# Graph network: edge messages, edge attention, gated update, two graph convolutions

A Trainium2 kernel in raw Bass, and a series of changes to it. Each change is traced through the code, then its result is given.

The kernel handles edges in tiles of 128, and one-hot matmuls on the tensor engine select node rows and sum edge values per destination block into `acc`. It runs through a send phase, a take phase, per-block dense phases (`n1`, `n2`, `n3`) and an edge softmax in groups of 16 tiles. The scalar engine copies transposes out of PSUM and evaluates the exponentials and gates, the vector engine builds the one-hots, adds the sums and normalises, and the DMA queues load and store the rows. The scalar, tensor and vector engines each run their own software pipeline, built by `staged` or `piped`, over small rings of buffers and PSUM banks. Explicit semaphore counts order producers, consumers and the reuse of each slot, and `Link` orders dependent operations on one engine.

## The inputs

The reference program's inputs, by name, type and shape:

~~~text
x: float32 [3125, 256]
src: int32 [53125]
dst: int32 [53125]
edge_attr_8: float32 [53125, 8]
edge_type_16: int32 [53125]
edge_weight: float32 [53125]
L0_gnn_W: float32 [256, 256]
L0_gnn_b: float32 [256]
L1_gnn_Wq: float32 [256, 256]
L1_gnn_Wk: float32 [256, 256]
L1_gnn_Wv: float32 [256, 256]
L1_gnn_Wo: float32 [256, 256]
L2_gnn_relvectors: float32 [16, 256]
L2_gnn_w_ih: float32 [768, 256]
L2_gnn_w_hh: float32 [768, 256]
L2_gnn_b_ih: float32 [768]
L2_gnn_b_hh: float32 [768]
L3_gnn_W1: float32 [256, 128]
L3_gnn_b1: float32 [128]
L3_gnn_W2: float32 [128, 64]
L3_gnn_b2: float32 [64]
L3_gnn_fc1_w: float32 [64, 128]
L3_gnn_fc1_b: float32 [128]
L3_gnn_fc2_w: float32 [128, 256]
L3_gnn_fc2_b: float32 [256]
~~~

## The kernel

This version passes the check below. Parts that the changes do not touch are left out, as marked.

~~~python
from contextlib import ExitStack
import concourse.bass as bass
from concourse import mybir
F32 = mybir.dt.float32
I32 = mybir.dt.int32
BF16 = mybir.dt.bfloat16
F16 = mybir.dt.float16
ALU = mybir.AluOpType
ACT = mybir.ActivationFunctionType
AX = mybir.AxisListType
ET = mybir.EngineType
P = 128
EPS = 1e-5
BIG = float(2**100)
RECW = 13
R_SRC, R_DST, R_TYPE, R_W, R_POS, R_BIAS = 0, 1, 2, 3, 4, 5
U = 8
GR = 16
PR = 4
WIN = 4
AHEAD = WIN * U
GRP = 16
GT = 5
GW = GT * P
GH = GW // 2
CH = 32
CUT = 3 * P
SLOTS = 4
NA = 6
class Link:
    def __init__(self, eng, sem, done=0, turn=None, per_turn=0):
        self.eng, self.sem, self.done, self.turn, self.per_turn, self.n = eng, sem, done, turn, per_turn, 0
# ... lines 33 to 39 left out
    def put(self, ins):
        self.n += 1
        ins.then_inc(self.sem, 1)
    def join(self):
        self.eng.wait_ge(self.sem, self.done + self.n)
    def end(self):
        assert self.turn is None or self.n == self.per_turn, (self.n, self.per_turn)
class Step:
    def __init__(self, base, off):
        self.base, self.off = base, off
    def __mul__(self, k):
        return Step(self.base * k, self.off * k)
    def __add__(self, k):
        return self.base + (self.off + k)
    def __sub__(self, k):
        return self + -k
def ds(start, n):
    return bass.ds(start.base + start.off if isinstance(start, Step) else start, n)
def column(ap, t, width=1, first=0, n=1):
    if isinstance(t, int):
        return ap[:, t * width + first:t * width + first + n]
    return ap[:, t.off * width + first:][:, bass.ds(t.base * width, n)]
def staged(eng, steps, size, *stages, tail=0):
    most = max(lead for lead, _ in stages)
    turns = (steps - most) // size - tail
    def peeled(begin, end):
        for t in range(begin, end):
            for lead, stage in stages:
                if 0 <= t + lead < steps:
                    stage(t + lead, (t + lead) % size, (t + lead) // size)
    peeled(-most, 0)
    with eng.Fori(0, turns) as i:
        for u in range(size):
            for lead, stage in stages:
                v = u + lead
                stage(Step(i * size, v), v % size, Step(i, v // size))
    peeled(turns * size, steps)
def piped(steps, *stages, size=2):
    for t in range(-max(lead for lead, _ in stages), steps):
        for lead, stage in stages:
            if 0 <= t + lead < steps:
                stage(t + lead, (t + lead) % size, (t + lead) // size)
def gnn_kernel(nc, x, src, dst, edge_attr, edge_type, edge_weight, w0, b0, wq, wk, wv, wo, rel,
               w_ih, w_hh, b_ih, b_hh, w1, b1, w2, b2, fc1_w, fc1_b, fc2_w, fc2_b, out, debug=None):
    N, D = x.shape
    E, H = edge_attr.shape
    NREL = rel.shape[0]
    D1, D2, DF = w1.shape[1], w2.shape[1], fc1_w.shape[1]
    DH = D // H
    NB = -(-N // P)
    NLAST = N - (NB - 1) * P
    EC = E // P
    EREST = E - EC * P
    T = -(-(-(-E // P) + NB - 1) // GRP) * GRP
    TT = -(-(-(-E // P) + NB - 1) // U) * U
    LAST = TT - (T - GRP)
    assert 0 < LAST <= GRP and T - TT < CH - 16
    NG = NB // GT
    NK = NB * NG
# ... lines 99 to 102 left out
    SCALE = float(DH) ** 0.5
    assert D == 256 and H * GRP == P and EREST < P
    tab_rec = nc.dram_tensor("tab_rec", (E + P, RECW), I32, kind="Internal").ap()
    MW = D + 2
    tab_m = nc.dram_tensor("tab_m", (E + P, MW), F32, kind="Internal").ap()
    tab_k = nc.dram_tensor("tab_k", (NB * P, D), F32, kind="Internal").ap()
    tab_v = nc.dram_tensor("tab_v", (NB * P, D), F32, kind="Internal").ap()
    tab_c = nc.dram_tensor("tab_c", (NK, 1), F32, kind="Internal").ap()
    tab_A = nc.dram_tensor("tab_A", (NG, NB, P, GW), F32, kind="Internal").ap()
    with ExitStack() as ctx:
        def sb(name, shape, dt=F32):
            return ctx.enter_context(nc.sbuf_tensor(name, shape, dt))
        def sem(name):
            return ctx.enter_context(nc.semaphore(name))
        X = sb("X", [P, NB * D])
        ACCW = D + H + NREL
        acc = sb("acc", [P, NB * ACCW])
        Q = sb("Q", [P, NB * D])
        S = sb("S", [P, T * H])
# ... lines 122 to 125 left out
        NWT = 10 + 2 * (3 * D // P)
        WT = sb("WT", [P, 2, NWT * P])
# ... lines 128 to 131 left out
        REL = sb("REL", [NREL, D])
        BO = {"ih": 0, "hh": 0, "b0": 0, "fc2": D, "fc1": 2 * D, "b1": 2 * D + DF, "b2": 0}
        BP = {"ih": 0, "hh": 1, "b0": 2, "fc2": 2, "fc1": 2, "b1": 2, "b2": 3}
# ... lines 135 to 143 left out
        G = sb("G", [P, GR, D + NREL])
        Gf = G[:, :, :].rearrange("p r n -> p (r n)")
        AB = Gf[:, 0:NA * GW].rearrange("p (r n) -> p r n", n=GW)
        BH = (EC + 1) // 2
# ... lines 148 to 154 left out
        WW = D + H + NREL
# ... lines 156 to 192 left out
        A = sb("A", [P, D])
        AT = sb("AT", [P, 2, P])
        XS = sb("XS", [P, D])
        XT = sb("XT", [P, 2, P])
        Y = sb("Y", [P, D])
        KV = sb("KV", [P, 2 * D])
        off = sb("off", [P, 4, 4])
        XT2 = oh[:, 0:2, :]
        sums = workf[:, 0:NB * H].rearrange("p (b h) -> p b h", h=H)
        TG = work[:, 1, 0:D]
        RT = acc[:, 0:2 * NB * P].rearrange("p (c n) -> p c n", c=2)
        cT = recf[0:NREL, 0:NB * P]
        n4b = recf[:, NB * P:NB * P + 2 * GW].rearrange("p (r n) -> p r n", r=2)
        n5b = recf[0:D2, NB * P + 2 * GW:NB * P + 4 * GW].rearrange("p (r n) -> p r n", r=2)
        assert NB * P + 4 * GW <= T * RECW and D2 + D1 <= D
        DB = S[:, 0:NB * P]
        W12 = KV[0:D2, 0:D]
        BB = KV[:, D:2 * D]
        FCT = A[:, 0:D2]
        FCB = A[:, P:2 * P]
# ... lines 213 to 223 left out
        GROUPS = T // GRP
# ... lines 225 to 228 left out
        DTW = P + 2
        MAXW = GROUPS * DTW // 2
        def turned_nodes(of, g):
            return of[:, 0:MAXW].bitcast(F16)[:, g * DTW:(g + 1) * DTW]
        def maxima(of, g):
            return of[:, MAXW + g * P:MAXW + (g + 1) * P]
        assert MAXW + GROUPS * P <= NB * D
        flags = dT
        AW = H + NREL
# ... lines 238 to 263 left out
        PSA = ctx.enter_context(nc.psum_tensor("PSA", [P, 8 * 512], F32))
        PS = [PSA[:, 512 * i:512 * (i + 1)] for i in range(8)]
# ... lines 266 to 274 left out
        def pairs(t):
            if isinstance(t, int) and t >= 512:
                return WT[:, 1, 2 * (t - 512):2 * (t - 512) + 2]
            return column(WT[:, 0, 0:1024], t, 2, 0, 2)
        block_sems = {}
        def s_(name):
            if name not in block_sems:
                block_sems[name] = sem(name)
            return block_sems[name]
# ... lines 284 to 294 left out
        def rows(ap, n):
            return ap.rearrange("(a n) -> a n", a=1)
# ... lines 297 to 305 left out
        NORMS = ["n1", "n2", "n3"]
        ROWS = [sem(f"rows{u}") for u in range(GR)]
# ... lines 308 to 323 left out
        def wait_old(eng, sem_, count):
            if not isinstance(count, int) or count > 0:
                eng.wait_ge(sem_, count + 0)
        def settle(eng):
            eng.sem_inc(passed, 1)
        def loaded(eng, row, t, most):
            _, values = nc.values_load_multi_w_load_instructions(column(row, t, 1, 0, U), engines=[eng],
                                                                 bass_reorder=False)
            return [v.with_bounds(min_val=0, max_val=most) for v in values]
# ... lines 333 to 383 left out
            def chunks(n):
                for i in range(n * NK, (n + 1) * NK):
                    if i >= NA:
                        pool.wait_ge(ab_used, i - NA + 1)
                    pool.dma_start(AB[:, i % NA, :], tab_A[i % NK // NB, i % NB]).then_inc(ab_in[i % NA], 16)
# ... lines 389 to 392 left out
            def __init__(self, eng, k):
                self.eng, self.k, self.held = eng, k, None
            def at(self, t, r):
                if r % U == 0:
                    self.held = loaded(self.eng, bs_row[self.k], t, NB - 1)
                return self.held[r % U]
        @block.sync
        def _(sp):
# ... lines 401 to 438 left out
            for r in range(GR):
                sp.wait_ge(pm.rows[r], 16 * len(range(r, TT, GR)))
            for t in range(0, TT, U):
                first = loaded(ET.SP, as_row[1], t, E)
                for u in range(0, U, 2):
                    r = (t + u) % GR
                    sp.wait_ge(p0.used, t + u + 1 + AHEAD - GR)
                    sp.dma_start(G[:, r, 0:MW], tab_m[bass.ds(first[u], P), :]).then_inc(p0.rows[r], 16)
            def store(ready, table, of):
                with sp.Fori(0, NB) as b:
                    sp.wait_ge(ready, b + 1)
                    for tb, o in zip(table, of):
                        sp.dma_start(tb[ds(b * P, P), :], o).then_inc(tabs, 16)
            store(s_("n1_kv"), (tab_k, tab_v), (KV[:, 0:D], KV[:, D:2 * D]))
            sp.wait_ge(s_("b_rows"), 1)
            with sp.Fori(0, 512 // U) as i:
                first = loaded(ET.SP, b_first, Step(i * U, 0), E)
                for u in range(U):
                    sp.dma_start(pairs(Step(i * U, u)), tab_m[bass.ds(first[u], P), D:MW]).then_inc(b_in, 16)
            for t in range(512, T2, U):
                first = loaded(ET.SP, b_first, t, E)
                for u in range(U):
                    sp.dma_start(pairs(t + u), tab_m[bass.ds(first[u], P), D:MW]).then_inc(b_in, 16)
            for k in range(NK):
                sp.wait_ge(b_stg, k + 1)
# ... lines 464 to 472 left out
        WMATS = [(w0, D), (wq, D), (wk, D), (wv, D), (wo, D), (w_ih, 3 * D), (w_hh, 3 * D)]
        WCOL = {}
# ... lines 475 to 479 left out
        def _(act):
# ... lines 481 to 483 left out
                r += n // P
            act.dma_start(W1[:, :, :], w1.rearrange("(c p) n -> p c n", p=P)).then_inc(ld_w, 16)
            act.dma_start(W2[:, :], w2).then_inc(ld_w, 16)
            act.dma_start(FC1[:, :], fc1_w).then_inc(ld_w, 16)
            act.dma_start(FC2[:, :], fc2_w).then_inc(ld_w, 16)
            act.dma_start(REL[:, :], rel).then_inc(ld_w, 16)
            act.wait_ge(v_set, 1)
            for n, b in (("b0", b0), ("ih", b_ih), ("hh", b_hh), ("fc1", fc1_b), ("fc2", fc2_b), ("b1", b1), ("b2", b2)):
                act.dma_start(brow[BP[n]:BP[n] + 1, BO[n]:BO[n] + b.shape[0]], rows(b, b.shape[0])).then_inc(ld_w, 16)
            for k, b in enumerate((b1, b2, fc1_b)):
                act.dma_start(bcols[0:b.shape[0], k:k + 1], b.rearrange("(p o) -> p o", o=1)).then_inc(ld_w, 16)
            for r in range(NWT):
                act.wait_ge(wt_t, r + 1)
                act.copy(WT[:, :, r * P:(r + 1) * P],
                         PS[r % 4][:, 0:2 * P].rearrange("p (c n) -> p c n", c=2)).then_inc(wt_c, 1)
            def norm_std(name):
                def stage(b, r, turn):
                    act.wait_ge(s_("var"), b + (NORMS.index(name) * NB + 1))
                    act.activation(mv[:, 2:3], mv[:, 1:2], ACT.Sqrt, bias=epsb[:, 0:1]).then_inc(s_("std"), 1)
                return stage
            def turned(name):
                def stage(t, r, turn):
                    act.wait_ge(s_(name + "_ohT"), t + 1)
                    act.wait_ge(s_(name + "_sel"), t + (1 + U - 4))
                    act.copy(ohT[:, r % 4, :], PS[r % 2][:, 0:P]).then_inc(s_(name + "_ohTc"), 1)
                return stage
            act.wait_ge(s_("places"), 1)
            act.sem_inc(s_("send_ohTc"), 2)
            staged(act, TT, U, (0, turned("send")))
            def clear(k):
                return act.mul(PS[4 + k % SLOTS][:, 0:D], iota_f[:, 0:D], 0.0)
            act.wait_ge(pm.added, TT + PR)
            for k in range(SLOTS):
                clear(k).then_inc(p0.added, 1)
            act.wait_ge(s_("take_tab"), 1)
            for k in range(NB):
                ended = act.value_load(tile_end[:, k:k + 1], min_val=0, max_val=T)
                act.wait_ge(p0.used, ended + AHEAD)
                act.copy(acc[:, k * ACCW:k * ACCW + D], PS[4 + k % SLOTS][:, 0:D]).then_inc(s_("take_in"), 1)
                act.wait_ge(s_("take_in"), k + 1)
                clear(k).then_inc(p0.added, 1)
            def n1_sums(b, r, turn):
                settle(act)
                act.copy(A[:, :], acc[:, ds(b * ACCW, D)]).then_inc(s_("n1_a"), 1)
            def n1_sums_turned(b, r, turn):
                act.wait_ge(s_("n1_aT"), b + 1)
                wait_old(act, s_("n1_h"), b)
                act.copy(AT[:, :, :], PS[0][:, 0:D].rearrange("p (c n) -> p c n", c=2)).then_inc(s_("n1_aTc"), 1)
            def n1_rows_turned(b, r, turn):
                act.wait_ge(s_("n1_xT"), b + 1)
                wait_old(act, s_("n1_qkv"), b)
                act.copy(XT[:, :, :], PS[2][:, 0:D].rearrange("p (c n) -> p c n", c=2)).then_inc(s_("n1_xTc"), 1)
            def n1_out(b, r, turn):
                act.wait_ge(s_("n1_qkv"), b + 1)
                act.mul(Q[:, ds(b * D, D)], PS[3][:, 0:D], SCALE).then_inc(s_("n1_q"), 1)
                wait_old(act, tabs, b * 32)
                act.copy(KV[:, :], PS[4][:, 0:2 * D]).then_inc(s_("n1_kv"), 1)
            act.wait_ge(s_("n1_free"), 1)
            staged(act, NB, 2, (2, n1_rows_turned), (4, n1_sums_turned), (5, n1_sums), (3, norm_std("n1")),
                   (2, n1_out))
            def scores_turned(g):
                act.wait_ge(s_("m_T"), g + 1)
                act.copy(S[:, g * P:(g + 1) * P], PS[2][:, 0:P]).then_inc(s_("m_Tc"), 1)
                act.copy(turned_nodes(acc, g)[:, 1:P + 1], PS[3][:, 0:P]).then_inc(s_("m_Tc"), 1)
            def keys_groups(t, r, turn):
                if r == 6 and turn > 0:
                    scores_turned(turn - 1)
            act.sem_inc(s_("keys_ohTc"), 2)
            turn_keys = turned("keys")
            piped(TT, (0, lambda t, r, turn: turn_keys(t, r % U, t // U)), (0, keys_groups), size=GRP)
            if LAST <= 6:
                scores_turned(GROUPS - 2)
            scores_turned(GROUPS - 1)
            act.wait_ge(s_("m_near"), GROUPS)
            act.copy(Q[:, 0:MAXW], acc[:, 0:MAXW]).then_inc(s_("m_kept"), 1)
            act.copy(Q[:, MAXW:MAXW + GROUPS * P], acc[:, MAXW:MAXW + GROUPS * P]).then_inc(s_("m_kept"), 1)
            def exponentials(g):
                act.wait_ge(s_("p_x"), g + 1)
                if g > 0:
                    act.wait_ge(s_("p_T"), g)
                act.activation(sg[:, :], sT[:, :], ACT.Exp).then_inc(s_("p_e"), 1)
            def shares_out(g):
                act.wait_ge(s_("p_T"), g + 1)
                if g > 1:
                    act.wait_ge(pv.used, (g - 1) * GRP + AHEAD)
                act.copy(shares[:, g % 2, :, 0:H], PS[g % 2][:, 0:P].rearrange("p (t h) -> p t h", h=H)
                         ).then_inc(s_("p_c"), 1)
            for g in range(GROUPS):
                exponentials(g)
                shares_out(g)
            def n2_turned(b, r, turn):
                act.wait_ge(s_("n2_aT"), b + 1)
                wait_old(act, s_("n2_h"), b - 1)
                act.copy((AT, XT)[r][:, :, :], PS[(0, 3)[r]][:, 0:D].rearrange("p (c n) -> p c n", c=2)
                         ).then_inc(s_("n2_aTc"), 1)
            piped(NB, (3, n2_turned), (1, norm_std("n2")))
            act.wait_ge(s_("n3_deg"), 1)
            act.activation(dinv[:, :], dinv[:, :], ACT.Sqrt).then_inc(s_("n3_degs"), 1)
            for i in range(7):
                n = min(512, NB * P - 512 * i)
                act.wait_ge(s_("c_T"), i + 1)
                act.copy(cT[:, 512 * i:512 * i + n], PS[i][0:NREL, 0:n]).then_inc(s_("c_Tc"), 1)
            act.wait_ge(s_("c_T"), 8)
            act.copy(FCT, PS[7][:, 0:D2]).then_inc(s_("c_Tc"), 1)
            act.wait_ge(s_("c_T"), 9)
            act.copy(W12, PS[7][0:D2, 256:256 + D]).then_inc(s_("c_Tc"), 1)
            act.copy(BB, PS[0][:, 0:D]).then_inc(s_("c_Tc"), 1)
            act.sem_inc(b_ev, SLOTS)
            for k in range(NK):
# ... lines 593 to 597 left out
                settle(act)
                act.copy(AB[:, k % SLOTS, :].rearrange("p (c n) -> p c n", c=2), slot).then_inc(b_stg, 1)
                act.wait_ge(b_stg, k + 1)
                act.mul(slot, slot, 0.0).then_inc(b_ev, 1)
# ... lines 602 to 614 left out
            def n3_in_turned(b, r, turn):
                act.wait_ge(s_("n3_aT"), b + 1)
                if b > 1:
                    act.wait_ge(s_("n3_g"), b - 1)
                act.copy((XT, AT)[r][:, :, :], PS[r][:, 0:D].rearrange("p (c n) -> p c n", c=2)
                         ).then_inc(s_("n3_aTc"), 1)
            def n3_gates(b, r, turn):
                act.wait_ge(s_("n3_g"), b + 1)
                wait_old(act, s_("n3_ln"), b)
                act.activation(gru[:, 0:2 * D], PS[(3, 6)[r]][:, 0:2 * D], ACT.Sigmoid).then_inc(s_("n3_rz"), 1)
                act.wait_ge(s_("n3_t"), b + 1)
                act.activation(gru[:, 2 * D:3 * D], TG, ACT.Tanh).then_inc(s_("n3_n"), 1)
                norm_std("n3")(b, r, turn)
            def n3_rows_turned(b, r, turn):
                act.wait_ge(s_("n3_xT"), b + 1)
                wait_old(act, s_("n3_h1"), b)
                act.copy(XT2[:, :, :], PS[5][:, 0:D].rearrange("p (c n) -> p c n", c=2)).then_inc(s_("n3_xTc"), 1)
            piped(NB, (2, n3_gates), (4, n3_in_turned), (2, n3_rows_turned))
            for g in range(NG):
# ... lines 634 to 637 left out
            def n5_std(g):
                act.wait_ge(s_("n5_var"), g + 1)
                act.activation(lnmv[:, :, 2], lnmv[:, :, 1], ACT.Sqrt, bias=epsb[:, 0:1]).then_inc(s_("n5_std"), 1)
# ... lines 641 to 649 left out
        def _(pe):
# ... lines 651 to 657 left out
            for k in range(2):
                pe.wait_ge(s_("v_cnt"), k + 1)
                pe.matmul(PS[5][0:NB, 0:1], cntn[k][:, :], ones[:, 0:1], start=True, stop=True).then_inc(pe_set, 1)
                pe.wait_ge(s_("v_nt"), 2 * k + 1)
                pe.matmul(PS[5][0:NB, 8:9], tri[:, :], small[0:NB, 1:2], start=True, stop=True).then_inc(pe_set, 1)
                pe.wait_ge(s_("v_nt"), 2 * k + 2)
                pe.wait_ge(wt_c, NWT)
# ... lines 665 to 667 left out
                pe.matmul(PS[4][:, 0:T], ones[0:NB, :], past, start=True, stop=True).then_inc(pe_set, 1)
            pe.wait_ge(v_set, 3)
            pe.matmul(PS[4][:, 0:NB], triP[:, :], cntn[1][:, :], start=True, stop=True)
            pe.matmul(PS[5][:, 0:NB], ones[:, :], cntn[1][:, :], start=True, stop=True).then_inc(pe_set, 1)
# ... lines 672 to 677 left out
            def bias(ps, name, n, off=0):
                k = BP[name]
                pe.matmul(ps, bpick[:, k * P:(k + 1) * P], bsplit[:, BO[name] + off:BO[name] + off + n],
                          start=True, stop=False)
            def times(ps, aT, name, off, n, start, stop=True):
                c0 = WCOL[name] + off
                for c in range(2):
                    last = pe.matmul(ps, aT[:, c, :], WT[:, c, c0:c0 + n],
                                     start=(start and c == 0), stop=(stop and c == 1))
                return last
            def turn2(ps, a):
                pe.transpose(ps[:, 0:P], a[:, 0:P], ident[:, :])
                return pe.transpose(ps[:, P:2 * P], a[:, P:2 * P], ident[:, :])
# ... lines 691 to 724 left out
            def itself(of, w, g, banks):
                for j in range(GT):
                    ps = PS[banks + (j >= 3)][0:w, (j - 3 * (j >= 3)) * P:(j - 3 * (j >= 3) + 1) * P]
                    pe.matmul(ps, of(g * GT + j), ident[:, :], start=False, stop=False)
            def turns(name):
                def stage(t, r, turn):
                    pe.wait_ge(s_(name + "_1h"), t + 1)
                    pe.wait_ge(s_(name + "_ohTc"), t + 1)
                    pe.transpose(PS[r % 2][:, 0:P], oh[:, r, :], ident[:, :]).then_inc(s_(name + "_ohT"), 1)
                return stage
# ... lines 735 to 754 left out
            def n1_turn_sums(b, r, turn):
                pe.wait_ge(s_("n1_a"), b + 1)
                wait_old(pe, s_("n1_aTc"), b)
                turn2(PS[0], A).then_inc(s_("n1_aT"), 1)
# ... lines 759 to 764 left out
            def n1_turn_rows(b, r, turn):
                pe.wait_ge(s_("n1_ln"), b + 1)
                wait_old(pe, s_("n1_xTc"), b)
                turn2(PS[2], XS).then_inc(s_("n1_xT"), 1)
            def n1_qkv(b, r, turn):
# ... lines 770 to 773 left out
                times(PS[4][:, 0:D], XT, "wk", 0, D, True)
                times(PS[4][:, D:2 * D], XT, "wv", 0, D, True).then_inc(s_("n1_qkv"), 1)
            staged(pe, NB, 2, (2, n1_turn_rows), (3, n1_w0), (4, n1_turn_sums), (2, n1_qkv))
            pe.wait_ge(s_("n1_kv"), NB)
            def pick_queries(t, r, turn):
                tile = tiles.at(t, r % U)
                pe.wait_ge(s_("keys_ohTc"), t + 3)
                pe.wait_ge(pk.used, t + (1 + AHEAD - PR))
                pe.matmul(PS[4 + r % PR][:, 0:D], ohT[:, r % 4, :], Q[:, ds(tile * D, D)],
                          start=True, stop=True).then_inc(s_("keys_sel"), 1)
            def turn_scores(g):
# ... lines 785 to 788 left out
                pe.transpose(PS[3][:, 0:P], dg[:, :], ident[:, :]).then_inc(s_("m_T"), 1)
            def keys_groups(t, r, turn):
                if r == 4 and turn > 0:
                    turn_scores(turn - 1)
# ... lines 793 to 797 left out
            turn_scores(GROUPS - 1)
            pe.wait_ge(s_("m_near"), GROUPS + 1)
            pe.sem_inc(pv.used, AHEAD)
            for k in range(GRP):
# ... lines 802 to 809 left out
            def turn_shares(g):
                pe.wait_ge(s_("p_e"), g + 1)
                if g > 1:
                    pe.wait_ge(s_("p_c"), g - 1)
                pe.transpose(PS[g % 2][:, 0:P], sg[:, :], ident[:, :]).then_inc(s_("p_T"), 1)
            def sum_values(t, r, turn):
                if r == 4 and turn + 1 < GROUPS:
                    turn_shares(turn + 1)
                if r == 0:
                    pe.wait_ge(s_("p_c"), turn + 1)
                    pe.wait_ge(s_("p_ty"), turn + 1)
                pe.wait_ge(s_("vals_vp"), t + 1)
                pe.wait_ge(s_("vals_1h"), t + 1)
                pe.wait_ge(pv.added, t + 1)
                pe.matmul(PS[4 + r % PR][:, 0:D], oh[:, r % U, :], work[:, r % 4, 0:D], start=True, stop=True)
                pe.matmul(PS[4 + r % PR][:, D:WW], oh[:, r % U, :], shares[:, turn % 2, r, :], start=True, stop=True
                          ).then_inc(pv.used, 1)
            turn_shares(0)
            piped(TT, (0, sum_values), size=GRP)
            def n2_wo(b, r, turn):
                pe.wait_ge(s_("n2_aTc"), b + 1)
                wait_old(pe, s_("n2_y"), b - 1)
                times(PS[1 + r][:, 0:D], (AT, XT)[r], "wo", 0, D, True).then_inc(s_("n2_h"), 1)
            def n2_turn(b, r, turn):
                pe.wait_ge(s_("n2_a"), b + 1)
                wait_old(pe, s_("n2_aTc"), b - 1)
                turn2(PS[(0, 3)[r]], (A, XS)[r]).then_inc(s_("n2_aT"), 1)
            piped(NB, (3, n2_turn), (2, n2_wo))
            pe.wait_ge(s_("n2_aTc"), NB)
            pe.wait_ge(s_("n2_y"), NB)
            pe.wait_ge(pv.added, TT + PR)
            for b in range(NB):
                last = pe.transpose(PS[b // 4][0:NREL, b % 4 * P:(b % 4 + 1) * P],
                                    acc[:, b * ACCW + D + H:(b + 1) * ACCW], ident[:, :])
# ... lines 844 to 849 left out
            bias(PS[0][:, 0:D], "fc2", D)
            pe.matmul(PS[0][:, 0:D], FCB, FC2[:, :], start=False, stop=True).then_inc(s_("c_T"), 1)
            pe.wait_ge(s_("c_Tc"), 10)
            pe.wait_ge(s_("b_v"), 4)
# ... lines 854 to 861 left out
            for t in range(T2):
# ... lines 863 to 873 left out
                pe.matmul(PSA[:, bass.ds(slot + 512, GH)], ohs[:, t % U, :], ohd[:, t % 4, GH:GW],
                          start=False, stop=True, skip_group_check=True).then_inc(b_step, 1)
            pe.wait_ge(b_ev, SLOTS + NK)
            def x_part(c):
                return lambda s: X[:, s * D + c * P:s * D + (c + 1) * P]
            def h_part(at, w):
                return lambda s: Q[:, s * D + at:s * D + at + w]
# ... lines 881 to 886 left out
                def evicted(k):
                    if g > 1:
                        pe.wait_ge(dn_ev, 4 * (g - 2) + k + 1)
# ... lines 890 to 895 left out
            def n3_gates(b, r, turn):
                pe.wait_ge(s_("n3_aTc"), b + 1)
                wait_old(pe, s_("n3_n"), b - 1)
                rz, nn = PS[(3, 6)[r]], PS[(4, 7)[r]]
                at, xt = RT[:, :, b * P:(b + 1) * P], (XT, AT)[r]
                pe.matmul(rz[:, 0:2 * D], bpick[:, 4 * P:5 * P], bsplit[:, 0:2 * D], start=True, stop=False)
                times(rz[:, 0:2 * D], at, "ih", 0, 2 * D, False, stop=False)
                times(rz[:, 0:2 * D], xt, "hh", 0, 2 * D, False)
                bias(nn[:, 0:D], "ih", D, 2 * D)
                times(nn[:, 0:D], at, "ih", 2 * D, D, False)
                bias(nn[:, D:2 * D], "hh", D, 2 * D)
                times(nn[:, D:2 * D], xt, "hh", 2 * D, D, False).then_inc(s_("n3_g"), 1)
            def n3_turn_in(b, r, turn):
                if b > 1:
                    pe.wait_ge(s_("n3_aTc"), b - 1)
                turn2(PS[r], X[:, b * D:(b + 1) * D]).then_inc(s_("n3_aT"), 1)
            def n3_turn_rows(b, r, turn):
                pe.wait_ge(s_("n3_ln"), b + 1)
                wait_old(pe, s_("n3_xTc"), b)
                turn2(PS[5], XS).then_inc(s_("n3_xT"), 1)
            def n3_w1(b, r, turn):
                pe.wait_ge(s_("n3_xTc"), b + 1)
# ... lines 918 to 943 left out
                    def scaled(k):
                        if g > 1:
                            pe.wait_ge(s_(taken), 2 * (g - 2) + k + 1)
# ... lines 947 to 953 left out
        def _(dve):
            lk = s_("v_link")
            link = Link(dve, lk)
            NOEDGE = 1 << 20
# ... lines 958 to 966 left out
            link(dve.memset(brow[:, :], 0.0))
            dve.memset(X[:, (NB - 1) * D:NB * D], 0.0).then_inc(v_set, 1)
            dve.wait_ge(ld_e, 160)
            link(dve.tensor_copy(recsf[:, :, R_SRC], in_src))
# ... lines 971 to 1017 left out
            link(dve.tensor_tensor_scan(place[:, :], ones[:, 0:NB], cnt[:, :], -1.0, ALU.mult, ALU.add))
            link(dve.tensor_tensor(place[:, :], place[:, :], cnt[:, :], ALU.subtract))
            link(dve.tensor_tensor(place[:, :], place[:, :], PS[4][:, 0:NB], ALU.add))
            link(dve.memset(ones_t, 1.0))
            link(dve.memset(pos, 0.0))
            for b in range(NB):
                link(dve.tensor_scalar(mask, tile_of, float(b), None, ALU.is_equal))
                link(dve.tensor_tensor_scan(run_to, ones_t, mask, place[:, b:b + 1], ALU.mult, ALU.add))
                link(dve.copy_predicated(pos, mask, run_to))
            dve.tensor_copy(recs[:, :, R_POS], pos).then_inc(recs_done, 1)
            link(dve.tensor_scalar(bcol[:, 0:NG], iota_f[:, 0:NG], float(GW), None, ALU.mult))
            for half in range(2):
                if half:
                    dve.wait_ge(s_("b_pe"), 1)
                cols = slice(half * BH, (half + 1) * BH)
# ... lines 1033 to 1044 left out
            dve.sem_inc(s_("b_cnt"), 1)
            dve.wait_ge(v_set, 3)
            link(dve.memset(posi[:, T:], 0))
            def places(c):
                dve.wait_ge(rec_in[c % 2], 16 * CH * (c // 2 + 1))
                k = slice(c * CH, (c + 1) * CH)
                link(dve.tensor_tensor(dstl[:, k], dstl[:, k], recf3[:, k, R_DST], ALU.add))
                link(dve.tensor_scalar(small_t[:, k], dstl[:, k], 0.0, None, ALU.is_ge))
                link(dve.scalar_tensor_tensor(small_t[:, k], dstl[:, k], float(P), small_t[:, k], ALU.is_lt, ALU.mult))
                link.put(dve.tensor_tensor(recf3[:, k, R_BIAS:], recf3[:, k, R_BIAS:],
                                           small_t[:, k, None].to_broadcast([P, CH, H]), ALU.mult))
                link.put(dve.tensor_copy(srci[:, k], recf3[:, k, R_SRC]))
                link.join()
                link(dve.tensor_scalar(small_t[:, k], small_t[:, k], -float(NOEDGE), float(NOEDGE), ALU.mult, ALU.add))
                link(dve.tensor_tensor(rec3[:, k, R_POS], rec3[:, k, R_POS], small_t[:, k], ALU.add))
                link(dve.tensor_copy(posi[:, k], rec3[:, k, R_POS]))
                dve.sem_inc(s_("places"), 1)
            places(0)
            def onehot(ready):
                def stage(t, r, turn):
                    dve.tensor_scalar(oh[:, r % U, :], iota_f[:, 0:P], column(dstl, t), None,
                                      ALU.is_equal).then_inc(ready, 1)
                return stage
            def add_up(p, w, k=0):
                held = Tiles(ET.DVE, k)
                def stage(t, r, turn):
                    tile = held.at(t, r % U)
                    to = acc[:, ds(tile * ACCW, w)]
                    dve.wait_ge(p.used, t + (1 + AHEAD))
                    dve.wait_ge(p.added, t + PR)
                    dve.tensor_tensor(to, to, PS[4 + r % PR][:, 0:w], ALU.add).then_inc(p.added, 1)
                return stage
            def norm(name, b, lkn, to):
                lkn(dve.bn_stats(stats[:, 0:6], Y[:, :]))
                settle(dve)
                dve.bn_aggr(mv[:, 0:2], stats[:, 0:6]).then_inc(s_("var"), 1)
                dve.wait_ge(s_("std"), b + (NORMS.index(name) * NB + 1))
                lkn(dve.reciprocal(mv[:, 3:4], mv[:, 2:3]))
                return dve.tensor_scalar(to, Y[:, :], mv[:, 0:1], mv[:, 3:4], ALU.subtract, ALU.mult)
            def message(t, r, turn):
                if not (isinstance(turn, int) and turn == 0):
                    dve.wait_ge(pm.rows[r], turn * 16 + 0)
                dve.wait_ge(s_("send_sel"), t + (1 + U))
                dve.tensor_scalar(G[:, r, 0:D], PS[4 + r % PR][:, 0:D], column(recf, t, RECW, R_W),
                                  None, ALU.mult).then_inc(pm.added, 1)
                dve.tensor_scalar(G[:, r, D:MW], column(recf, t, RECW, R_SRC, 2),
                                  1.0, None, ALU.mult).then_inc(pm.oh, 1)
            def next_places(t, r, turn):
                if t % CH == CH - 16 and t // CH + 1 < T // CH:
                    places(t // CH + 1)
            dve.sem_inc(pm.added, PR)
            piped(TT, (4, onehot(s_("send_1h"))), (0, message), (0, next_places), size=GR)
            dve.wait_ge(pm.oh, TT)
            link(dve.tensor_scalar(tz3[:, :, 0], bs_row[1], 1, None, ALU.add))
            link(dve.tensor_scalar(tz3[:, :, 1], bs_row[1], SLOTS - 1, None, ALU.bitwise_and))
            link(dve.tensor_scalar(tz3[:, :, 1], tz3[:, :, 1], 9, None, ALU.logical_shift_left))
            link(dve.tensor_scalar(tz3[:, :, 1], tz3[:, :, 1], 512 * 4, None, ALU.add))
            link(dve.memset(tile_end[:, NB - 1:NB], TT))
            dve.sem_inc(s_("take_tab"), 1)
            def onehot_src(t, r, turn):
                dve.wait_ge(p0.rows[r], turn * 16 + (p0.base[r] + 16))
                dve.wait_ge(p0.used, t + (AHEAD + 1 - U))
                dve.tensor_scalar(oh[:, r % U, :], iota_f[:, 0:P], G[:, r, D:D + 1], column(offs, t), ALU.subtract,
                                  ALU.is_equal).then_inc(p0.oh, 1)
            piped(TT, (0, onehot_src), size=GR)
            dve.wait_ge(ld_x, 32)
            dve.wait_ge(p0.added, SLOTS + NB)
            dve.wait_ge(b_cc, 32)
            bl = link2 = Link(dve, lk, link.n)
            cells = smalli[0:NK, 0:1]
            bl(dve.tensor_scalar(cells, bcol[0:NK, 5:6], float(P - 1), None, ALU.add))
# ... lines 1116 to 1157 left out
            def score(t, r, turn):
                dve.wait_ge(pk.used, t + (1 + AHEAD))
                dve.tensor_reduce(column(S, t, H, 0, H),
                                  prod[:, r % 4, :].rearrange("p (h d) -> p h d", h=H), AX.X, ALU.add
                                  ).then_inc(s_("keys_red"), 1)
            def group_scores(g):
                dve.wait_ge(s_("keys_red"), min((g + 1) * GRP, TT) + 4)
                if g > 0:
                    dve.wait_ge(s_("m_T"), g)
# ... lines 1167 to 1184 left out
            def keys_groups(t, r, turn):
                if r == 1 and turn > 0:
                    group_scores(turn - 1)
                if r == 9 and turn > 0:
                    group_maxima(turn - 1)
# ... lines 1190 to 1237 left out
            def softmax(g):
                nodes, best = turned_nodes(Q, g)[:, 1:P + 1], maxima(Q, g)
                link2.put(dve.tensor_scalar(fl[:, :], nodes, near3[:, 2, g:g + 1], -BIG, ALU.not_equal, ALU.mult))
                link2.put(dve.tensor_scalar(la[:, :], nodes, near3[:, 3, g:g + 1], -BIG, ALU.not_equal, ALU.mult))
                link2.join()
                link2(dve.scalar_tensor_tensor(ms[:, :], fl[:, :], far[:, g:g + 1], best, ALU.add, ALU.max))
                link2(dve.scalar_tensor_tensor(ms[:, :], la[:, :], far[:, GROUPS + g:GROUPS + g + 1], ms[:, :],
                                               ALU.add, ALU.max))
                if g > 0:
                    dve.wait_ge(s_("p_e"), g)
                dve.tensor_tensor(sT[:, :], S[:, g * P:(g + 1) * P], ms[:, :], ALU.subtract).then_inc(s_("p_x"), 1)
                if g > 1:
                    dve.wait_ge(pv.used, (g - 1) * GRP + AHEAD)
                dve.tensor_tensor(shares[:, g % 2, :, H:AW], iota_f[:, None, 0:NREL].to_broadcast([P, GRP, NREL]),
                                  recf3[:, g * GRP:(g + 1) * GRP, R_TYPE:R_TYPE + 1].to_broadcast([P, GRP, NREL]),
                                  ALU.is_equal).then_inc(s_("p_ty"), 1)
            def weigh(t, r, turn):
                if r == 0:
                    dve.wait_ge(s_("p_c"), turn + 1)
                dve.wait_ge(pv.used, t + (1 + AHEAD - 4))
                dve.wait_ge(pv.rows[r], turn * 16 + (pv.base[r] + 16))
# ... lines 1259 to 1262 left out
            def vals_groups(t, r, turn):
                if r == 2 and turn + 1 < GROUPS:
                    softmax(turn + 1)
            dve.sem_inc(pv.added, PR)
            softmax(0)
            piped(TT, (6, onehot(s_("vals_1h"))), (2, weigh), (0, add_up(pv, WW)), (0, vals_groups), size=GRP)
            dve.wait_ge(pv.added, TT + PR)
            acc3 = acc[:, :].rearrange("p (b w) -> p b w", w=ACCW)
            dve.wait_ge(s_("p_ty"), GROUPS)
            dve.wait_ge(s_("p_c"), GROUPS)
            link2(dve.tensor_scalar(sums, acc3[:, :, D:D + H], 1e-30, None, ALU.max))
            link2(dve.reciprocal(sums, sums))
            def n2_divide(b, r, turn):
                wait_old(dve, s_("n2_aT"), b - 1)
                dve.tensor_tensor((A, XS)[r][:, :].rearrange("p (h d) -> p h d", h=H),
                                  acc3[:, b, 0:D].rearrange("p (h d) -> p h d", h=H),
                                  sums[:, b, :, None].to_broadcast([P, H, DH]), ALU.mult
                                  ).then_inc(s_("n2_a"), 1)
            def n2_in(b, r, turn):
                dve.wait_ge(s_("n2_h"), b + 1)
                dve.tensor_tensor(Y[:, :], X[:, b * D:(b + 1) * D], PS[1 + r][:, 0:D], ALU.add
                                  ).then_inc(s_("n2_y"), 1)
                dve.wait_ge(s_("n2_y"), b + 1)
                link2(dve.bn_stats(stats[:, 0:6], Y[:, :]))
                dve.bn_aggr(mv[:, 0:2], stats[:, 0:6]).then_inc(s_("var"), 1)
            def n2_out(b, r, turn):
                dve.wait_ge(s_("std"), NB + b + 1)
                link2(dve.reciprocal(mv[:, 3:4], mv[:, 2:3]))
                link2(dve.tensor_scalar(X[:, b * D:(b + 1) * D], Y[:, :], mv[:, 0:1], mv[:, 3:4],
                                        ALU.subtract, ALU.mult))
            piped(NB, (1, n2_in), (4, n2_divide), (1, n2_out))
            link2(dve.tensor_reduce(dinv[:, :], acc3[:, :, D + H:ACCW], AX.X, ALU.add))
            dve.tensor_scalar(dinv[:, :], dinv[:, :], 1.0, None, ALU.add).then_inc(s_("n3_deg"), 1)
            dve.wait_ge(s_("n2_aT"), NB)
            dve.tensor_copy(FCB, bcols[:, 2:3].to_broadcast([P, P])).then_inc(s_("fcb"), 1)
            dve.wait_ge(s_("n3_degs"), 1)
            link2(dve.reciprocal(dinv[:, :], dinv[:, :]))
# ... lines 1300 to 1322 left out
            def ends(t, r, turn):
                pair = pairs(t)
                dve.wait_ge(b_step, t + 5)
                dve.tensor_scalar(ohd[:, r % 4, :], iota_h, pair[:, 1:2], None, ALU.is_equal).then_inc(b_oh, 1)
                dve.tensor_scalar(ohs[:, r, :], iota_h[:, 0:P], pair[:, 0:1], None, ALU.is_equal).then_inc(b_oh, 1)
            for t in range(T2):
                ends(t, t % U, t // U)
# ... lines 1330 to 1332 left out
                link2.put(dve.reciprocal(DB[:, 512 * i:512 * i + n], DB[:, 512 * i:512 * i + n]))
            link2.join()
            def n3_rows(b, r, turn):
                ln = Link(dve, s_("n3_link"), 0, b, 8)
                xb = X[:, ds(b * D, D)]
                nn = PS[(4, 7)[r]]
                dve.wait_ge(s_("n3_rz"), b + 1)
                ln(dve.tensor_tensor(TG, gru[:, 0:D], nn[:, D:2 * D], ALU.mult))
                dve.tensor_tensor(TG, TG, nn[:, 0:D], ALU.add).then_inc(s_("n3_t"), 1)
                dve.wait_ge(s_("n3_n"), b + 1)
                ln(dve.tensor_tensor(Y[:, :], xb, gru[:, 2 * D:3 * D], ALU.subtract))
                ln(dve.tensor_tensor(Y[:, :], Y[:, :], gru[:, D:2 * D], ALU.mult))
                ln(dve.tensor_tensor(Y[:, :], Y[:, :], gru[:, 2 * D:3 * D], ALU.add))
                ln(dve.tensor_tensor(Y[:, :], Y[:, :], xb, ALU.add))
                wait_old(dve, s_("n3_xT"), b)
                norm("n3", b, ln, XS[:, :]).then_inc(s_("n3_ln"), 1)
                dve.wait_ge(s_("n3_ln"), b + 1)
                settle(dve)
                ln(dve.tensor_tensor(xb, XS[:, :], BB, ALU.add))
                ln.end()
            def n3_features(b, r, turn):
                dve.wait_ge(s_("n3_h1"), b + 1)
                dve.tensor_scalar(Q[:, ds(b * D, D1)], PS[2][:, 0:D1], dinv[:, ds(b, 1)], None, ALU.mult
                                  ).then_inc(s_("n3_h"), 1)
# ... lines 1357 to 1403 left out
_INS = ['x', 'src', 'dst', 'edge_attr_8', 'edge_type_16', 'edge_weight', 'L0_gnn_W', 'L0_gnn_b', 'L1_gnn_Wq',
# ... lines 1405 to 1407 left out
def kernel(**inputs):
# ... lines 1409 to 1414 left out
    for name in _INS:
        a = _np.ascontiguousarray(inputs[name])
        arrays[f"in_{name}_dram"] = a
        args.append(nc.dram_tensor(f"in_{name}_dram", a.shape, _mybir.dt.from_np(a.dtype), kind="ExternalInput").ap())
    out = nc.dram_tensor("out_0_dram", tuple(inputs['x'].shape), _mybir.dt.float32, kind="ExternalOutput").ap()
# ... lines 1420 to 1423 left out
~~~

## The check

Each version is built for the chip and then run in the instruction-level simulator with its race detector on. The run must end, and the outputs must be finite and agree with the reference within bounds. A version can fail by a data race (a PSUM bank conflict among them), a semaphore race, a deadlock, NaN or inf, wrong values, a read of memory that it has not written, or a refusal by the build. The simulator fills memory that was never written with NaN and refuses most reads of bytes that still belong to an earlier tile.

## Change 1, to the kernel above

~~~diff
--- before.py
+++ after.py
@@ -1268,8 +1268,6 @@
             piped(TT, (6, onehot(s_("vals_1h"))), (2, weigh), (0, add_up(pv, WW)), (0, vals_groups), size=GRP)
             dve.wait_ge(pv.added, TT + PR)
             acc3 = acc[:, :].rearrange("p (b w) -> p b w", w=ACCW)
-            dve.wait_ge(s_("p_ty"), GROUPS)
-            dve.wait_ge(s_("p_c"), GROUPS)
             link2(dve.tensor_scalar(sums, acc3[:, :, D:D + H], 1e-30, None, ALU.max))
             link2(dve.reciprocal(sums, sums))
             def n2_divide(b, r, turn):
~~~

The change removes the vector engine's waits for `p_ty` and `p_c` to reach `GROUPS`, which stood before `sums` is computed. Two things are to be checked: whether the remaining waits on `pv.used` and `pv.added` order the last writes and reads of `shares` before what follows, and whether every read of the `work` bytes under `sums` has ended before `sums` is first written.

`shares` has two writers: ACT in `shares_out`, counted by `p_c`, and DVE in `softmax`, counted by `p_ty`. PE reads it in `sum_values`, where `if r == 0:` waits for both at `turn + 1`. `0 < LAST` puts step `T - GRP`, the first of turn `GROUPS - 1`, below `TT`, so PE sees both at `GROUPS` before its last group. `pe.sem_inc(pv.used, AHEAD)` opens that count at 32 and every step adds one. `add_up` at step `TT - 1` waits for `TT + 32`, which is all of them, so the two removed counts are already implied.

`sums` covers the start of `work`. PE reads `work[:, r % 4, 0:D]`, after `vals_vp` reaches `t + 1`, in the matmul in front of the one that raises `pv.used`. The Trainium skill ("TensorE: Matmul & The Clock Gate") states that matmuls end in program order, so the count covers that read in all four slots. `pv.added` starts at `PR` = 4 and gains `TT`; reaching `TT + PR` also ends every add into `acc`, from which `sums` is computed.

Verdict: it passes the check.

Result: the version passed the check.

## Change 2, to the kernel above

~~~diff
--- before.py
+++ after.py
@@ -619,7 +619,7 @@
                 act.copy((XT, AT)[r][:, :, :], PS[r][:, 0:D].rearrange("p (c n) -> p c n", c=2)
                          ).then_inc(s_("n3_aTc"), 1)
             def n3_gates(b, r, turn):
-                act.wait_ge(s_("n3_g"), b + 1)
+                act.wait_ge(s_("n3_rzsum"), b + 1)
                 wait_old(act, s_("n3_ln"), b)
                 act.activation(gru[:, 0:2 * D], PS[(3, 6)[r]][:, 0:2 * D], ACT.Sigmoid).then_inc(s_("n3_rz"), 1)
                 act.wait_ge(s_("n3_t"), b + 1)
@@ -900,7 +900,7 @@
                 at, xt = RT[:, :, b * P:(b + 1) * P], (XT, AT)[r]
                 pe.matmul(rz[:, 0:2 * D], bpick[:, 4 * P:5 * P], bsplit[:, 0:2 * D], start=True, stop=False)
                 times(rz[:, 0:2 * D], at, "ih", 0, 2 * D, False, stop=False)
-                times(rz[:, 0:2 * D], xt, "hh", 0, 2 * D, False)
+                times(rz[:, 0:2 * D], xt, "hh", 0, 2 * D, False).then_inc(s_("n3_rzsum"), 1)
                 bias(nn[:, 0:D], "ih", D, 2 * D)
                 times(nn[:, 0:D], at, "ih", 2 * D, D, False)
                 bias(nn[:, D:2 * D], "hh", D, 2 * D)
@@ -1336,6 +1336,7 @@
                 ln = Link(dve, s_("n3_link"), 0, b, 8)
                 xb = X[:, ds(b * D, D)]
                 nn = PS[(4, 7)[r]]
+                dve.wait_ge(s_("n3_g"), b + 1)
                 dve.wait_ge(s_("n3_rz"), b + 1)
                 ln(dve.tensor_tensor(TG, gru[:, 0:D], nn[:, D:2 * D], ALU.mult))
                 dve.tensor_tensor(TG, TG, nn[:, 0:D], ALU.add).then_inc(s_("n3_t"), 1)
~~~

The change lets the scalar engine start the sigmoid on a new semaphore `n3_rzsum`, raised after the `rz` sums, and has the vector engine wait on `n3_g` itself in `n3_rows`. Two things are to be checked: whether the sigmoid's read of `PS[(3, 6)[r]]` is free of matmuls still writing that bank, and whether every reader of `nn` and every reuse of the buffers remains ordered after `n3_g`.

`rz` is `PS[3]` or `PS[6]`, and with `D == 256` its `2 * D` columns fill one bank of 512 floats. `n3_rzsum` rises on the matmul that `times` returns last for "hh". The Trainium skill ("TensorE: Matmul & The Clock Gate") states that matmuls end in program order, so the bias and "ih" sums have ended too. The matmuls that follow in PE's `n3_gates` write `nn`, in `PS[4]` or `PS[7]`, and the next block takes the other `rz`. PE returns to a bank at block b only after `n3_n` reaches `b - 1`. That tanh waited for `n3_t`, which DVE raises after `n3_rz`, so the old sigmoid has ended.

DVE reads `nn` twice in `n3_rows`, and both reads stand after the added `dve.wait_ge(s_("n3_g"), b + 1)`. DVE's later write of `xb` stands there as well. `n3_in_turned` keeps its own wait for `n3_g` at `b - 1` before it refills `XT` or `AT`. Before the change ACT waited for `n3_g` at `b + 1` before it raised `n3_rz`, and DVE already waited for `n3_rz` there, so the new wait closes no circle.

Verdict: it passes the check.

Result: the version passed the check.

## Change 3, on top of change 1

This one passes the check and is taken as given; later changes start from it.

~~~diff
--- before.py
+++ after.py
@@ -198,7 +198,6 @@
         KV = sb("KV", [P, 2 * D])
         off = sb("off", [P, 4, 4])
         XT2 = oh[:, 0:2, :]
-        sums = workf[:, 0:NB * H].rearrange("p (b h) -> p b h", h=H)
         TG = work[:, 1, 0:D]
         RT = acc[:, 0:2 * NB * P].rearrange("p (c n) -> p c n", c=2)
         cT = recf[0:NREL, 0:NB * P]
@@ -573,10 +572,9 @@
                 shares_out(g)
             def n2_turned(b, r, turn):
                 act.wait_ge(s_("n2_aT"), b + 1)
-                wait_old(act, s_("n2_h"), b - 1)
-                act.copy((AT, XT)[r][:, :, :], PS[(0, 3)[r]][:, 0:D].rearrange("p (c n) -> p c n", c=2)
-                         ).then_inc(s_("n2_aTc"), 1)
-            piped(NB, (3, n2_turned), (1, norm_std("n2")))
+                wait_old(act, s_("n2_h"), b)
+                act.copy(AT[:, :, :], PS[0][:, 0:D].rearrange("p (c n) -> p c n", c=2)).then_inc(s_("n2_aTc"), 1)
+            staged(act, NB, 2, (1, norm_std("n2")), (3, n2_turned))
             act.wait_ge(s_("n3_deg"), 1)
             act.activation(dinv[:, :], dinv[:, :], ACT.Sqrt).then_inc(s_("n3_degs"), 1)
             for i in range(7):
@@ -829,12 +827,12 @@
             def n2_wo(b, r, turn):
                 pe.wait_ge(s_("n2_aTc"), b + 1)
                 wait_old(pe, s_("n2_y"), b - 1)
-                times(PS[1 + r][:, 0:D], (AT, XT)[r], "wo", 0, D, True).then_inc(s_("n2_h"), 1)
+                times(PS[1 + r][:, 0:D], AT, "wo", 0, D, True).then_inc(s_("n2_h"), 1)
             def n2_turn(b, r, turn):
                 pe.wait_ge(s_("n2_a"), b + 1)
-                wait_old(pe, s_("n2_aTc"), b - 1)
-                turn2(PS[(0, 3)[r]], (A, XS)[r]).then_inc(s_("n2_aT"), 1)
-            piped(NB, (3, n2_turn), (2, n2_wo))
+                wait_old(pe, s_("n2_aTc"), b)
+                turn2(PS[0], A).then_inc(s_("n2_aT"), 1)
+            staged(pe, NB, 2, (2, n2_wo), (3, n2_turn))
             pe.wait_ge(s_("n2_aTc"), NB)
             pe.wait_ge(s_("n2_y"), NB)
             pe.wait_ge(pv.added, TT + PR)
@@ -1267,28 +1265,27 @@
             softmax(0)
             piped(TT, (6, onehot(s_("vals_1h"))), (2, weigh), (0, add_up(pv, WW)), (0, vals_groups), size=GRP)
             dve.wait_ge(pv.added, TT + PR)
-            acc3 = acc[:, :].rearrange("p (b w) -> p b w", w=ACCW)
-            link2(dve.tensor_scalar(sums, acc3[:, :, D:D + H], 1e-30, None, ALU.max))
-            link2(dve.reciprocal(sums, sums))
             def n2_divide(b, r, turn):
-                wait_old(dve, s_("n2_aT"), b - 1)
-                dve.tensor_tensor((A, XS)[r][:, :].rearrange("p (h d) -> p h d", h=H),
-                                  acc3[:, b, 0:D].rearrange("p (h d) -> p h d", h=H),
-                                  sums[:, b, :, None].to_broadcast([P, H, DH]), ALU.mult
+                ln = Link(dve, s_("m_la"), 0, b, 2)
+                ln(dve.tensor_scalar(small[:, 0:H], acc[:, ds(b * ACCW + D, H)], 1e-30, None, ALU.max))
+                ln(dve.reciprocal(small[:, 8:8 + H], small[:, 0:H]))
+                ln.end()
+                wait_old(dve, s_("n2_aT"), b)
+                settle(dve)
+                dve.tensor_tensor(A[:, :].rearrange("p (h d) -> p h d", h=H),
+                                  acc[:, ds(b * ACCW, D)].rearrange("p (h d) -> p h d", h=H),
+                                  small[:, 8:8 + H, None].to_broadcast([P, H, DH]), ALU.mult
                                   ).then_inc(s_("n2_a"), 1)
-            def n2_in(b, r, turn):
+            def n2_rows(b, r, turn):
+                ln = Link(dve, s_("n2_link"), 0, b, 3)
                 dve.wait_ge(s_("n2_h"), b + 1)
-                dve.tensor_tensor(Y[:, :], X[:, b * D:(b + 1) * D], PS[1 + r][:, 0:D], ALU.add
+                dve.tensor_tensor(Y[:, :], X[:, ds(b * D, D)], PS[1 + r][:, 0:D], ALU.add
                                   ).then_inc(s_("n2_y"), 1)
                 dve.wait_ge(s_("n2_y"), b + 1)
-                link2(dve.bn_stats(stats[:, 0:6], Y[:, :]))
-                dve.bn_aggr(mv[:, 0:2], stats[:, 0:6]).then_inc(s_("var"), 1)
-            def n2_out(b, r, turn):
-                dve.wait_ge(s_("std"), NB + b + 1)
-                link2(dve.reciprocal(mv[:, 3:4], mv[:, 2:3]))
-                link2(dve.tensor_scalar(X[:, b * D:(b + 1) * D], Y[:, :], mv[:, 0:1], mv[:, 3:4],
-                                        ALU.subtract, ALU.mult))
-            piped(NB, (1, n2_in), (4, n2_divide), (1, n2_out))
+                ln(norm("n2", b, ln, X[:, ds(b * D, D)]))
+                ln.end()
+            staged(dve, NB, 2, (1, n2_rows), (4, n2_divide))
+            acc3 = acc[:, :].rearrange("p (b w) -> p b w", w=ACCW)
             link2(dve.tensor_reduce(dinv[:, :], acc3[:, :, D + H:ACCW], AX.X, ALU.add))
             dve.tensor_scalar(dinv[:, :], dinv[:, :], 1.0, None, ALU.add).then_inc(s_("n3_deg"), 1)
             dve.wait_ge(s_("n2_aT"), NB)
~~~

## Change 4, on top of change 3

~~~diff
--- before.py
+++ after.py
@@ -486,7 +486,6 @@
             act.dma_start(FC1[:, :], fc1_w).then_inc(ld_w, 16)
             act.dma_start(FC2[:, :], fc2_w).then_inc(ld_w, 16)
             act.dma_start(REL[:, :], rel).then_inc(ld_w, 16)
-            act.wait_ge(v_set, 1)
             for n, b in (("b0", b0), ("ih", b_ih), ("hh", b_hh), ("fc1", fc1_b), ("fc2", fc2_b), ("b1", b1), ("b2", b2)):
                 act.dma_start(brow[BP[n]:BP[n] + 1, BO[n]:BO[n] + b.shape[0]], rows(b, b.shape[0])).then_inc(ld_w, 16)
             for k, b in enumerate((b1, b2, fc1_b)):
@@ -508,10 +507,10 @@
                 return stage
             act.wait_ge(s_("places"), 1)
             act.sem_inc(s_("send_ohTc"), 2)
-            staged(act, TT, U, (0, turned("send")))
+            staged(act, T, U, (0, turned("send")))
             def clear(k):
                 return act.mul(PS[4 + k % SLOTS][:, 0:D], iota_f[:, 0:D], 0.0)
-            act.wait_ge(pm.added, TT + PR)
+            act.wait_ge(pm.added, T + PR)
             for k in range(SLOTS):
                 clear(k).then_inc(p0.added, 1)
             act.wait_ge(s_("take_tab"), 1)
@@ -538,8 +537,8 @@
                 wait_old(act, tabs, b * 32)
                 act.copy(KV[:, :], PS[4][:, 0:2 * D]).then_inc(s_("n1_kv"), 1)
             act.wait_ge(s_("n1_free"), 1)
-            staged(act, NB, 2, (2, n1_rows_turned), (4, n1_sums_turned), (5, n1_sums), (3, norm_std("n1")),
-                   (2, n1_out))
+            staged(act, NB, 2, (2, norm_std("n1")), (1, n1_out), (4, n1_sums_turned), (5, n1_sums),
+                   (2, n1_rows_turned))
             def scores_turned(g):
                 act.wait_ge(s_("m_T"), g + 1)
                 act.copy(S[:, g * P:(g + 1) * P], PS[2][:, 0:P]).then_inc(s_("m_Tc"), 1)
@@ -549,9 +548,7 @@
                     scores_turned(turn - 1)
             act.sem_inc(s_("keys_ohTc"), 2)
             turn_keys = turned("keys")
-            piped(TT, (0, lambda t, r, turn: turn_keys(t, r % U, t // U)), (0, keys_groups), size=GRP)
-            if LAST <= 6:
-                scores_turned(GROUPS - 2)
+            piped(T, (0, lambda t, r, turn: turn_keys(t, r % U, t // U)), (0, keys_groups), size=GRP)
             scores_turned(GROUPS - 1)
             act.wait_ge(s_("m_near"), GROUPS)
             act.copy(Q[:, 0:MAXW], acc[:, 0:MAXW]).then_inc(s_("m_kept"), 1)
~~~

The change removes the scalar engine's wait on `v_set` before the bias loads, runs its `send` and `keys` loops to `T`, and reorders its `n1` stages. Two things are to be checked: whether the loads into `brow` are still ordered after the vector engine's memset of `brow`, and whether the other engines raise `send_ohT`, `keys_ohT` and `pm.added` as far as the scalar engine waits.

DVE clears the bias buffer with `link(dve.memset(brow[:, :], 0.0))` and raises `v_set` on the memset after it, that of `X`. ACT's seven bias loads write rows of `brow`; the first, `b0`, goes to row 2 from column 0. The deleted `act.wait_ge(v_set, 1)` stood directly in front of them. The loads of `W1`, `W2`, `FC1`, `FC2` and `REL` that now precede them wait for nothing. The Trainium skill ("DMA: Bandwidth & Descriptors") states that DMA engines do not wait on semaphores, so here the order of ACT's loads after DVE's memset must come from a wait on the issuing sequencer. The load and the memset thus write the same bytes unordered, and a memset that lands second leaves the bias at zero.

`send_ohT` gains one per step of `turns`, each behind `send_1h`, which DVE raises `TT` times; `pm.added` ends at `TT + PR`. When `T` is `TT + 8`, ACT's send loop and its wait for `T + PR` ask for 8 more than arrive. That second fault lies behind the bias loads on ACT, so the data race on `brow` is met first.

Verdict: it fails with a data race.

Result: the version failed with a data race.

~~~text
RaceCondition: Single-core race (core 0)
WRITE(oh) without proper synchronization with prior op WRITE(oh) which is DVE instruction #10, but this WRITE is only synchronized with DVE instructions through #0. The current op is SDMA packets on HWDGE queue of Activation (qActDynamicHW) engines 0 (#12 on engine 0).
Prior Instruction I-49950 : DVE Memset wait:S[v_link]>=9 out=[dt.float32@oh_set:[[1024, 4], [1, 768]]] mode=Const constant=0  update:S[v_link]++1
Current Instruction I-15061 : ACT DMACopy out=[dt.float32@oh_set+2048:[[1024, 1], [1, 256]]] in=[dt.float32@in_L0_gnn_b_dram_set:[[256, 1], [1, 256]]] queue=qActDynamicHW mode=Copy oob_is_err=True cce_op=AluOpType.bypass single_packet=False ant_dge_precooked=True  update:S[ld_w]+=16
~~~
